# A change to a kernel

A Trainium2 kernel in raw Bass. Each change is traced through the code before it is run; then its result is given, and at the end why.

## The inputs

From the reference program:

~~~python
kernel_name = 'mk_flamingo_gated_d4_seqx_r4_7f114c'
~~~

The reference program's inputs, by name, type and shape:

~~~text
x: float32 [8, 512, 256]
ctx_1024: float32 [8, 512, 256]
itok_BxS2_0_2047: int32 [8, 512]
mask_BxS2_ik0: int32 [8, 512]
g_xattn: float32 [4]
g_ffn: float32 [4]
L0_xattn_Wq: float32 [256, 256]
L0_xattn_bq: float32 [256]
L0_xattn_Wk: float32 [256, 256]
L0_xattn_bk: float32 [256]
L0_xattn_Wv: float32 [256, 256]
L0_xattn_bv: float32 [256]
L0_xattn_Er: float32 [512, 16]
L0_ffn_w_gate: float32 [768, 256]
L0_ffn_w_up: float32 [768, 256]
L0_ffn_w_down: float32 [256, 768]
L1_xattn_Wq: float32 [256, 256]
L1_xattn_Wkv: float32 [256, 512]
L1_xattn_Wproj: float32 [256, 256]
L1_xattn_bproj: float32 [256]
L1_ffn_router_w: float32 [16, 256]
L1_ffn_correction_bias: float32 [16]
L1_ffn_gate_w: float32 [16, 256, 64]
L1_ffn_up_w: float32 [16, 256, 64]
L1_ffn_down_w: float32 [16, 64, 256]
L1_ffn_shared_gate_w: float32 [512, 256]
L1_ffn_shared_up_w: float32 [512, 256]
L1_ffn_shared_down_w: float32 [256, 512]
L2_xattn_igate_w: float32 [8, 768]
L2_xattn_igate_b: float32 [8]
L2_xattn_fgate_w: float32 [8, 768]
L2_xattn_fgate_b: float32 [8]
L2_xattn_ln_scale: float32 [256]
L2_ffn_wqkv: float32 [2, 256, 1536]
L2_ffn_q_scale: float32 [2, 64]
L2_ffn_k_scale: float32 [2, 64]
L2_ffn_wo: float32 [2, 512, 256]
L2_ffn_ln_g: float32 [2, 256]
L2_ffn_ln_b: float32 [2, 256]
L2_ffn_w1: float32 [2, 256, 1364]
L2_ffn_b1: float32 [2, 1364]
L2_ffn_w2: float32 [2, 682, 256]
L2_ffn_b2: float32 [2, 256]
L3_xattn_Wq: float32 [256, 256]
L3_xattn_bq: float32 [256]
L3_xattn_Wk: float32 [256, 256]
L3_xattn_bk: float32 [256]
L3_xattn_Wv: float32 [256, 256]
L3_xattn_bv: float32 [256]
L3_xattn_Wo: float32 [256, 256]
L3_xattn_bo: float32 [256]
L3_ffn_router_prob: float32 [4, 512, 4]
L3_ffn_norm_w: float32 [256]
L3_ffn_norm_b: float32 [256]
L3_ffn_q_w: float32 [256, 256]
L3_ffn_q_b: float32 [256]
L3_ffn_k_w: float32 [256, 256]
L3_ffn_k_b: float32 [256]
L3_ffn_v_w: float32 [256, 256]
L3_ffn_v_b: float32 [256]
L3_ffn_o_w: float32 [256, 256]
L3_ffn_o_b: float32 [256]
~~~

## The kernel

This version passes the check below. Parts that the changes do not touch are left out, as marked.

~~~python
import math
from contextlib import ExitStack, contextmanager
import concourse.bass as bass
from concourse import mybir
STAGES = (0, 1, 2, 3, 4, 5, 6, 7)
F32 = mybir.dt.float32
BF16 = mybir.dt.bfloat16
F32R = mybir.dt.float32r
ALU = mybir.AluOpType
ACT = mybir.ActivationFunctionType
AX = mybir.AxisListType
P = 128
NB = 8
S = 512
D = 256
NT = S // P
TT = NB * NT
KT = D // P
TOK = NB * S
BIG = 1.0e30
LN_EPS = 1e-5
ds = bass.ds
TERMS = ((1, 1), (2, 1), (3, 1), (1, 2), (2, 2), (1, 3))
def alone(eng):
    eng.nop(nofuse=True)
class Chain:
    def __init__(self, eng, sem):
        self.eng, self.sem, self.base, self.n = eng, sem, 0, 0
    def at(self, base):
        self.base, self.n = base, 0
# ... lines 31 to 34 left out
    def wait(self, n=None):
        self.eng.wait_ge(self.sem, self.base + (self.n if n is None else n))
# ... lines 37 to 42 left out
def phase(nc, name, sems):
    with ExitStack() as ctx:
        got = {s: nc.alloc_semaphore(f"{name}_{s}") for s in sems.split()}
        def sb(what, shape, dt=F32):
            return ctx.enter_context(nc.sbuf_tensor(f"{name}_{what}", shape, dt))
        def ps(what, shape, dt=F32):
            return ctx.enter_context(nc.psum_tensor(f"{name}_{what}", shape, dt))
        yield got, sb, ps
    nc.clear_and_free_semaphores(list(got.values()))
    nc.all_engine_barrier()
def w_view(w):
    return w.rearrange("(k p) n -> p k n", p=P)
def constants(nc, G, a):
    with phase(nc, "const", "loaded ones stored done") as (s, sb, ps):
# ... lines 57 to 59 left out
        with nc.Block() as block:
            @block.sync
            def _(sp):
                sp.dma_start(G.X[:, :, :], a["x"].rearrange("b (t p) d -> p (b t) d", p=P)).then_inc(s["loaded"], 16)
# ... lines 64 to 90 left out
def qkv(nc, G, name, src, jobs, weights, vjob, qdst, ctx=None, affine=None, tile_k=None, nlog=0):
# ... lines 92 to 96 left out
    turned = sorted({j[0] for j in jobs})
    scaled = sorted({(j[3], j[4]) for j in jobs if j[3] and j[4] != 1.0})
    with phase(nc, name, "w c0 c1 c_free stats rstd xn xn_free xt_ps xt_ps_free xt xt_free "
               "job job_free q32 q32_free parts parts_st0 parts_st1 parts_st2 parts_st3 wt v v_free v_sb v_st0 v_st1 dvc poolc actc") as (s, sb, ps):
        W = {k: sb(k, shape) for k, (view, shape) in weights.items()}
        Wt = {k: sb(f"{k}_turned", weights[k][1]) for k in turned}
        xn = sb("xn", [P, 2, NT, D])
        xT = sb("xT", [P, 2, KT, S])
# ... lines 105 to 120 left out
        with nc.Block() as block:
            @block.sync
            def _(sp):
# ... lines 124 to 133 left out
                def load(b, p):
                    if ctx is not None:
                        sp.wait_ge(s["c_free"], b + 1)
                        sp.dma_start(cT[:, p], ctx.rearrange("(k p) t -> p k t", p=P)[:, :, ds(b * S, S)]).then_inc(s[f"c{p}"], 16)
# ... lines 138 to 218 left out
            def _(act):
# ... lines 220 to 227 left out
                with act.Fori(0, NB // 2) as it:
                    for p in range(2):
# ... lines 230 to 232 left out
                        for k in range(KT):
                            if affine:
                                last = nc.scalar.activation(xT[:, p, k, :], xps[:, k, :], ACT.Identity,
                                                            scale=W[affine[0]][:, k:k + 1], bias=W[affine[1]][:, k:k + 1])
# ... lines 237 to 313 left out
def split_qkv(nc, G, name, src, jobs, weights, vjob, ctx=None, affine=None, tile_k=None):
    nj = len(jobs)
    scaled = sorted({(j[0], j[4]) for j in jobs if j[4] != 1.0} | {(j[3], j[4]) for j in jobs if j[3] and j[4] != 1.0})
    vw, vsrc, vb, vdst, H, DH = vjob
    VT = NT // 2
    with phase(nc, name, "w ws c0 c1 c_free stats rstd xn xn_free xt_ps xt_ps_free xt xt_free "
               "job job_free hi lo v v_free v_sb ones st0 st1 st2 st3 v_st0 v_st1 dvc poolc") as (s, sb, ps):
        W = {k: sb(k, shape) for k, (view, shape) in weights.items()}
        xn = sb("xn", [P, 2, NT, D])
        xT = sb("xT", [P, 2, KT, S])
# ... lines 324 to 341 left out
                def load(b, p):
                    if ctx is not None:
                        sp.wait_ge(s["c_free"], b + 1)
                        sp.dma_start(cT[:, p], ctx.rearrange("(k p) t -> p k t", p=P)[:, :, ds(b * S, S)]).then_inc(s[f"c{p}"], 16)
# ... lines 346 to 525 left out
def grouped_attention(nc, G, name, qs, ks, vs, H, DH, odst, sums, maskrow=None):
# ... lines 527 to 543 left out
    HL = HF // NG
# ... lines 545 to 547 left out
    with phase(nc, name, "qk00 qk01 qk02 qk03 qk10 qk11 qk12 qk13 v0 v1 ones0 ones1 score maxed split shift_cp shift_in0 shift_in1 tscore expo pv o_free o_st0 o_st1 poolc") as (s, sb, ps):
        Q = sb("Q", [P, 2, HF, S])
        K = sb("K", [P, 2, HF, S])
# ... lines 551 to 569 left out
        with nc.Block() as block:
# ... lines 571 to 723 left out
            def _(pool):
# ... lines 725 to 729 left out
                def load(p, g, b):
                    cols = slice(g * HL, (g + 1) * HL)
                    sem = s[f"qk{p}{g}"]
                    for r in range(RP):
                        o = r * ROW
                        for dst, order, src in ((Q, (0, 0, 1), qs), (K, (0, 1, 0), ks)):
                            for i, part in enumerate(order):
                                pool.dma_start(dst[o + i * DH:o + (i + 1) * DH, p, cols], rows(src, part, r, g, b)).then_inc(sem, 16)
                        if maskrow is not None:
                            pool.dma_start(K[o + KS:o + KS + 1, p, cols], maskrow[ds(b, 1), :].unsqueeze(1).broadcast_to([1, HL, S])).then_inc(sem, 16)
                def values(p, b):
                    pool.dma_start(V[:, p], vs.rearrange("(t p) h d -> p t h d", p=P)[:, ds(b * NT, NT)]).then_inc(s[f"v{p}"], 16)
                def split(G1, slot, part):
# ... lines 743 to 745 left out
                    hi, lo = mparts[:, part, :, 0, :], mparts[:, part, :, 1, :]
# ... lines 747 to 779 left out
            def _(act):
                def shift(G1, slot, bank, at=None, free=None):
# ... lines 782 to 786 left out
                    nc.scalar.copy(ssb[:, slot, :].bitcast(F32R), bps[0:2 * HG, bank, :]).then_inc(s["shift_cp"], 1)
# ... lines 788 to 813 left out
def outproj(nc, G, name, src, w, shape, bias, gate, onto, also=None, tile_k=None, sums=None, H=16):
    KO = shape[1]
# ... lines 816 to 818 left out
    XR = 3
    with phase(nc, name, "sums0 sums1 inv high halves h_st0 h_st1 rows0 rows1 w wh wl sel both b gb o0 o1 o2 r xn xh xl y y_add added biased") as (s, sb, ps):
        W = sb("W", shape)
# ... lines 822 to 825 left out
        rows = sb("rows", [2 * H, NB, S])
        one = sb("one", [2 * H, H])
        sel = sb("sel", [2 * H, KO, P])
        xT = sb("xT", [P, XR, KO, S])
        xn = sb("xn", [P, 2, KO, S])
        xh = sb("xh", [P, 2, KO, S])
        xl = sb("xl", [P, 2, KO, S])
        B = sb("B", [P, D])
        rps = ps("rps", [P, RB, S])
# ... lines 835 to 841 stand in the diff
            if n > 0:
                eng.wait_ge(s[what], n)
        def terms(p, t):
            ks = tile_k(t) if tile_k else [(k, P) for k in range(KO)]
            m = min(D, sum(r for _, r in ks))
            cols = slice(t * P, (t + 1) * P)
            return m, [(x[0:r, p, k, cols], y[0:r, k, 0:m]) for k, r in ks for x, y in ((xh, Wh), (xh, Wl), (xl, Wh))]
        with nc.Block() as block:
            @block.sync
            def _(sp):
                def load(b):
                    if b >= XR:
                        sp.wait_ge(s["xn"], (b - XR + 1) * KO)
                    sp.dma_start(xT[:, b % XR], src.rearrange("(k p) t -> p k t", p=P)[:, :, b * S:(b + 1) * S]).then_inc(s[f"o{b % XR}"], 16)
                def totals(i):
                    x, y = PARTS[i]
                    sp.dma_start(rs[:, x:y, :], sums[x:y].rearrange("b h t -> b (h t)").rearrange("b (p c) -> p b c", p=P)).then_inc(s[f"sums{i}"], 16)
                def spread(i):
                    x, y = PARTS[i]
                    sp.wait_ge(s["halves"], i + 1)
                    for v in range(2):
                        sp.dma_start(stored[x:y, v].rearrange("b (p c) -> p b c", p=P), halves[:, x:y, v, :]).then_inc(s[f"h_st{i}"], 16)
                def collect(i):
                    x, y = PARTS[i]
# ... lines 866 to 889 stand in the diff
                def project(b):
                    pe.wait_ge(s["xl"], b + 1)
                    for v in range(2):
                        wait(pe, "y_add", (b - 2) * 2 + v + 1)
                        for t in (2 * v, 2 * v + 1):
                            m, pairs = terms(b % 2, t)
                            o = yps[:, b % 2 * 2 + v, (t % 2) * D:(t % 2) * D + m]
                            for i, (x, y) in enumerate(pairs):
# ... lines 898 to 900 left out
                spread(0)
                pe.wait_ge(s["wl"], 1)
                for b in range(NB):
                    if b + 1 < NB:
                        spread(b + 1)
                    project(b)
            @block.scalar
            def _(act):
                act.wait_ge(s["w"], 16)
                nc.scalar.copy(fast(Wh[:, :, :]), W[:, :, :]).then_inc(s["wh"], 1)
                for b in range(NB):
                    wait(act, "y", (b - 1) * 2)
                    for k in range(KO):
                        act.wait_ge(s["xn"], b * KO + k + 1)
                        nc.scalar.copy(fast(xh[:, b % 2, k, :]), xn[:, b % 2, k, :]).then_inc(s["xh"], 1)
            @block.gpsimd
            def _(pool):
                nc.gpsimd.tensor_tensor(one[:, :], G.ident[0:2 * H, 0:H], G.ident[0:2 * H, H:2 * H], ALU.add).then_inc(s["both"], 1)
                pool.wait_ge(s["both"], 1)
                nc.gpsimd.tensor_copy(fast(sel[:, :, :].rearrange("h k (n r) -> h (k n) r", r=DH)), one[:, :].unsqueeze(2).broadcast_to([2 * H, H, DH])).then_inc(s["sel"], 1)
                pool.wait_ge(s["wh"], 1)
                nc.gpsimd.tensor_tensor(fast(Wl[:, :, :]), W[:, :, :], Wh[:, :, :], ALU.subtract).then_inc(s["wl"], 1)
# ... lines 923 to 939 left out
            def _(dve):
# ... lines 941 to 948 left out
                def scale(b):
# ... lines 950 to 954 left out
                def lower(b):
                    dve.wait_ge(s["xh"], (b + 1) * KO)
                    wait(dve, "y", (b - 1) * 2)
                    nc.vector.tensor_tensor(fast(xl[:, b % 2]), xn[:, b % 2], xh[:, b % 2], ALU.subtract).then_inc(s["xl"], 1)
# ... lines 959 to 989 left out
def normalise(nc, G, name, src, dst, absmax=None):
# ... lines 991 to 1049 left out
                nc.vector.tensor_copy(f[:, :], m[:, :]).then_inc(s["dvc"], 1)
                dve.wait_ge(s["dvc"], 1)
                nc.vector.tensor_scalar(o[:, :].bitcast(F32R), f[:, :], 0.0, -BIG, ALU.is_equal, ALU.mult).then_inc(s["cast"], 1)
MAGIC = 12582912.0
def turn(nc, G, name, src, dst, quant=None):
    with phase(nc, name, "ready turned copied dvc") as (s, sb, ps):
        rows = sb("rows", [P, 2, NT, D])
        xps = ps("xps", [P, 2, KT, S])
        with nc.Block() as block:
            @block.vector
            def _(dve):
                ch = Chain(dve, s["dvc"])
                with dve.Fori(0, NB // 2) as it:
                    for p in range(2):
# ... lines 1064 to 1067 left out
                        if quant is not None:
                            ch.link(nc.vector.tensor_scalar(rows[:, p], x, G.quant[:, quant, 1:2], MAGIC, ALU.mult, ALU.add))
                            nc.vector.tensor_scalar(rows[:, p], rows[:, p], MAGIC, G.quant[:, quant, 0:1], ALU.subtract, ALU.mult).then_inc(s["ready"], 1)
                        else:
                            ch.mark(nc.vector.tensor_copy(rows[:, p], x))
                            ch.wait()
                            dve.sem_inc(s["ready"], 1)
            @block.tensor
            def _(pe):
                pe.sem_inc(s["turned"], 2)
                with pe.Fori(0, NB // 2) as it:
                    for p in range(2):
                        b = it * 2 + p
                        pe.wait_ge(s["ready"], b + 1)
                        pe.wait_ge(s["copied"], b + 1)
# ... lines 1083 to 1087 left out
            def _(act):
                act.sem_inc(s["copied"], 2)
                with act.Fori(0, NB // 2) as it:
                    for p in range(2):
                        b = it * 2 + p
                        act.wait_ge(s["turned"], b + 3)
                        for k in range(KT):
                            last = nc.scalar.copy(dst[:, k, ds(b * S, S)], xps[:, p, k, :])
                        last.then_inc(s["copied"], 1)
def grid(nc, G, name, maxima, what):
    with phase(nc, name, "mx all dvc") as (s, sb, ps):
        m = sb("m", [P, len(maxima)])
        g = sb("g", [P, len(maxima)])
        with nc.Block() as block:
            @block.vector
            def _(dve):
                ch = Chain(dve, s["dvc"])
                for i, x in enumerate(maxima):
                    last = nc.vector.tensor_reduce(m[:, i:i + 1], x, AX.X, ALU.max)
                last.then_inc(s["mx"], 1)
                dve.wait_ge(s["all"], 1)
                for i, q in enumerate(what):
                    ch.link(nc.vector.tensor_scalar(G.quant[:, q, 0:1], g[:, i:i + 1], 1.0 / 32767.0, 1e-12, ALU.mult, ALU.max))
                    nc.vector.reciprocal(G.quant[:, q, 1:2], G.quant[:, q, 0:1])
            @block.gpsimd
# ... lines 1113 to 1131 stand in the diff
                dve.wait_ge(s["w"], 48)
                flat = raw[:, :].rearrange("p w n k -> p (w n) k")
                a2, s2, i2 = (x[:, :].rearrange("p w n -> p (w n)") for x in (amax, sc, inv))
                ch.link(nc.vector.tensor_reduce(a2, flat, AX.X, ALU.max, apply_absolute_value=True))
                ch.link(nc.vector.tensor_scalar(s2, a2, 1.0 / 7.0, 1e-12, ALU.mult, ALU.max))
                ch.link(nc.vector.reciprocal(i2, s2))
                ch.link(nc.vector.tensor_tensor(flat, flat, i2.unsqueeze(2).broadcast_to([P, 3 * NBK, 32]), ALU.mult))
                ch.link(nc.vector.tensor_scalar(flat, flat, MAGIC, None, ALU.add))
# ... lines 1140 to 1167 stand in the diff
    with ExitStack() as ctx:
# ... lines 1169 to 1219 stand in the diff
            return act_[:, :, ds(i * S + x * W2, W2)] if not isinstance(i, int) else act_[:, :, i * S + x * W2:i * S + (x + 1) * W2]
        with phase(nc, "f1b", "set pre r sig weighed") as (s, psb, ps):
            sg = psb("sg", [P, 2, FT, W2])
            magic = psb("magic", [P, 1])
            with nc.Block() as block:
                @block.vector
                def _(dve):
                    def rounded(i):
                        for x in range(2):
# ... lines 1229 to 1246 stand in the diff
                    with dve.Fori(0, NB - 1) as i:
                        rounded(i + 1)
                        weigh(i)
                    weigh(NB - 1)
                @block.scalar
                def _(act):
                    def scaled(i):
                        for x in range(2):
                            nc.scalar.activation(half(i, x), half(i, x), ACT.Identity, scale=G.quant[:, 2, 1:2], bias=magic[:, 0:1]).then_inc(s["pre"], 1)
                    def sigmoid(i, before):
                        for x in range(2):
# ... lines 1258 to 1264 stand in the diff
                    scaled(1)
                    sigmoid(0, None)
                    with act.Fori(0, NB - 2) as i:
                        scaled(i + 2)
# ... lines 1269 to 1328 stand in the diff
            yps = ps("yps", [P, 4, S])
            with nc.Block() as block:
                @block.vector
                def _(dve):
                    ch = Chain(dve, s["dvc"])
                    dve.sem_inc(s["y_free"], 2)
                    g = G.gate[:, 4:5]
                    def grid_rows(i, c):
                        x = act_[:, :, ds(i * S + c * (S // 2), S // 2)]
                        dve.wait_ge(s["h_free"], i * 2 + c + 1)
                        ch.link(nc.vector.tensor_scalar(h[:, c], x, G.quant[:, 4, 1:2], MAGIC, ALU.mult, ALU.add))
                        nc.vector.tensor_scalar(h[:, c], h[:, c], MAGIC, G.quant[:, 4, 0:1], ALU.subtract, ALU.mult).then_inc(s["h"], 1)
                    def add(i, c):
                        dve.wait_ge(s["y"], i * 2 + c + 1)
                        x = G.X[:, ds(i * NT + c * 2, 2), :].rearrange("p t d -> p (t d)")
# ... lines 1344 to 1368 left out
def route(nc, G, name, xT, rw, bias, comb_rows):
    E, GR, EPG, TOPG, TOPK = 16, 4, 4, 2, 4
    QT = TT // 4
    with phase(nc, name, "w lg lg_cp lt sc comb ct ct_cp out dvc") as (s, sb, ps):
# ... lines 1373 to 1375 left out
        before = sb("before", [P, E, E])
# ... lines 1377 to 1380 left out
        hi = sb("hi", [P, TT, GR, 2])
        lo = sb("lo", [P, TT, GR, 2])
# ... lines 1383 to 1475 left out
def gated_mlp(nc, G, name, front, wg, wu, wd, NF, func, onto, gate, bg=None, bu=None, bd=None, comb=None, routed=0):
    shift = isinstance(front, tuple)
    LAG, HR = 3, 4
    with phase(nc, name, "w0 w1 whi wlo small in0 in1 zero stats rstd xn xt_ps x32 xh xl hid c0 c1 c2 c3 "
# ... lines 1480 to 1484 left out
        def chunks():
# ... lines 1486 to 1488 left out
            for half in range(2):
                lo, hi = half * NF // 2, (half + 1) * NF // 2
# ... lines 1491 to 1504 left out
        gl = sb("gl", [P, 3, S])
# ... lines 1506 to 1508 left out
        xh = sb("xh", [P, 2, KT, S])
        xl = sb("xl", [P, 2, KT, S])
# ... lines 1511 to 1517 left out
            rows = sb("rows", [P, 2, NT, D // 2])
# ... lines 1519 to 1524 left out
        gps = ps("gps", [P, 2, S])
        ups = ps("ups", [P, 2, S])
# ... lines 1527 to 1533 left out
        def fast(x):
            return x.bitcast(F32R)
# ... lines 1536 to 1566 left out
        with nc.Block() as block:
# ... lines 1568 to 1600 left out
            def _(pool):
# ... lines 1602 to 1611 left out
                def lower(b, p):
                    pool.wait_ge(s["xh"], b + 1)
                    alone(pool)
                    x = x32[:, :, :] if shift else front[:, :, ds(b * S, S)]
                    nc.gpsimd.tensor_tensor(fast(xl[:, p]), x, xh[:, p], ALU.subtract).then_inc(s["xl"], 1)
# ... lines 1617 to 1713 left out
                def upper(b, p):
                    if shift:
                        act.wait_ge(s["xt_ps"], b + 1)
                        if not isinstance(b, int) or b > 0:
                            alone(act)
                            act.wait_ge(s["xl"], b)
                        for k in range(KT):
                            last = nc.scalar.activation(x32[:, k, :], spare(p, k), ACT.Identity, scale=aff[:, 0, k:k + 1], bias=aff[:, 1, k:k + 1])
                        last.then_inc(s["x32"], 1)
                        act.wait_ge(s["x32"], b + 1)
                    if not isinstance(b, int) or b > 1:
                        alone(act)
                        act.wait_ge(s["u"], (b - 1) * NF)
                    x = x32[:, :, :] if shift else front[:, :, ds(b * S, S)]
                    nc.scalar.copy(fast(xh[:, p]), x).then_inc(s["xh"], 1)
# ... lines 1729 to 1808 left out
                    nc.vector.tensor_tensor(fast(hl[:, m_slot(p, m), :]), h32[:, m % 2, :], hh[:, m_slot(p, m), :], ALU.subtract).then_inc(s["lo"], 1)
# ... lines 1810 to 1844 left out
    for lo, hi in ((0, 112), (112, P - 1)):
# ... lines 1846 to 1859 left out
        xh = sb("xh", [P, 2, KT, S])
        xl = sb("xl", [P, 2, KT, S])
# ... lines 1862 to 1880 left out
        def fast(x):
            return x.bitcast(F32R)
# ... lines 1883 to 2000 left out
                act.sem_inc(s["copied"], 2)
                act.sem_inc(s["turned"], 2)
                def upper(b, p):
                    act.wait_ge(s["xt_ps"], b + 1)
                    nc.scalar.copy(fast(xh[:, p]), xps[:, :, :]).then_inc(s["xh"], 1)
# ... lines 2006 to 2068 left out
                def lower(b, p):
                    dve.wait_ge(s["xh"], b + 1)
                    nc.vector.tensor_tensor(fast(xl[:, p]), xps[:, :, :], xh[:, p], ALU.subtract).then_inc(s["xl"], 1)
# ... lines 2072 to 2074 left out
                    nc.vector.tensor_tensor(fast(Wl[:, :, part]), stage[:, :, part], Wh[:, :, part], ALU.subtract).then_inc(s["wl"], 1)
# ... lines 2076 to 2119 left out
                def scaled(at):
                    p, it, b, u = at
                    i, t, n = u % 2, u // 2, b * NU + u
                    dve.wait_ge(s["rot"], n + 1 + 2)
                    alone(dve)
                    dve.wait_ge(s["rn"], b * NT + t + 1)
                    alone(dve)
                    dve.wait_ge(s["tp"], n - 1 + NU)
                    nc.vector.tensor_tensor(heads(rot[:, :]), heads(straight[:, u, :]),
                                            rn[:, ds(b * NT + t, 1), H:2 * H].rearrange("p o h -> p (o h)").unsqueeze(2).broadcast_to([P, H, DH]),
                                            ALU.mult).then_inc(s["scaled"], 1)
# ... lines 2131 to 2160 left out
                dve.sem_inc(s["scaled"], NT)
# ... lines 2162 to 2171 left out
def cell_gates(nc, G, name, xT, a, Mrow, gT, eT):
    H = 8
    NH = NB * H
    with phase(nc, name, "w c0 c1 gi raw lay lin ex ln sc m_st tp tp_cp dvc actc") as (s, sb, ps):
        W = sb("W", [P, 6, 2 * H])
        bias = sb("bias", [2 * H, 1])
        cT = sb("cT", [P, 2, KT, S])
        raw = sb("raw", [2 * H, TOK])
# ... lines 2180 to 2185 left out
        gps = ps("gps", [P, 2, S])
# ... lines 2187 to 2253 left out
def cell(nc, G, name, xT, ctx, Mrow, gT, eT, ln_scale, gate):
# ... lines 2255 to 2263 left out
    HH = H // 2
    KR = 3 * DH
    RING = 3
    PARTS = 6 * HH * 16
    with phase(nc, name, "w c0 c1 qh kh ql kl parts0 parts1 vt vcp vones m0 m1 m2 diag d score ct zero pv kept turned lg den0 den1 den2 normed bn stats held rstd centred out tri tri0") as (s, sb, ps):
# ... lines 2269 to 2273 left out
        Q = sb("Q", [KR, 2, HH, S])
        K = sb("K", [KR, 2, HH, S])
# ... lines 2276 to 2291 left out
        def fast(x):
            return x.bitcast(F32R)
# ... lines 2294 to 2357 left out
                def spread(b):
                    pool.wait_ge(s["stats"], b + 1)
                    alone(pool)
                    wait(pool, "out", b)
                    nc.gpsimd.tensor_scalar(var[:, :], mv[:, :, 1], LN_EPS, None, ALU.add).then_inc(s["held"], 1)
                    pool.wait_ge(s["held"], b + 1)
                    nc.gpsimd.tensor_tensor(rstd[:, :], var[:, :], G.mhalf[:, 0:NT], ALU.pow).then_inc(s["rstd"], 1)
# ... lines 2365 to 2555 left out
def windowed_attention(nc, G, name, qs, ks, vs, rn, wo, onto):
# ... lines 2557 to 2559 left out
    W = 2 * P
    lds = " ".join(f"ld{p}{j}" for p in range(2) for j in range(NPAIR))
    with phase(nc, name, lds + " hi split v0 v1 wo wh wl mask score least bias expo recip normed turned cp pv upper lower y y_add poolc") as (s, sb, ps):
        Q = sb("Q", [P, 2, 2, NPAIR, S])
# ... lines 2564 to 2583 left out
        def fast(x):
            return x.bitcast(F32R)
# ... lines 2586 to 2626 left out
                def load(p, j, b):
                    for x, src in ((Q, qs), (K, ks)):
                        pool.dma_start(x[:, p, 1, j, :], src[j * P:(j + 1) * P, ds(b * S, S)]).then_inc(s[f"ld{p}{j}"], 16)
# ... lines 2630 to 2640 left out
                def batch(p, b, it, more):
                    for j in range(NPAIR):
                        pool.wait_ge(s["score"], b * NU + (j + 1) * 2)
                        alone(pool)
                        if more:
                            load(p, j, b + 2)
                        split(1 - p, j, b + 1, it + p)
# ... lines 2648 to 2745 left out
                def upper(u):
                    act.wait_ge(s["pv"], u.g + 1 + 2)
                    alone(act)
                    act.wait_ge(s["y"], u.g + 1)
                    nc.scalar.copy(fast(oh[:, u.j % 2, :]), ops[:, u.j % 2, :]).then_inc(s["upper"], 1)
# ... lines 2751 to 2765 left out
                dve.sem_inc(s["turned"], 4)
                dve.sem_inc(s["lower"], 2)
# ... lines 2768 to 2772 left out
                nc.vector.tensor_tensor(fast(Wl[:, :, :]), stage, Wh[:, :, :], ALU.subtract).then_inc(s["wl"], 1)
# ... lines 2774 to 2800 left out
                def lower(u):
                    dve.wait_ge(s["upper"], u.g + 1)
                    alone(dve)
                    nc.vector.tensor_tensor(fast(ol[:, u.j % 2, :]), ops[:, u.j % 2, :], oh[:, u.j % 2, :], ALU.subtract).then_inc(s["lower"], 1)
# ... lines 2805 to 2850 left out
        rows = sb("rows", [P, RS, RW])
# ... lines 2852 to 2920 left out
                def load(b, r):
                    p = b % 2
                    if r < 2 * QH:
                        dst, src, what = ((Q, qs, "q"), (K, ks, "k"))[r // QH]
                        h = r % QH * (H // QH)
                        pool.dma_start(dst[:, p, h:h + H // QH, :], src.rearrange("r (d h) t -> (r d) h t", h=H)[:, h:h + H // QH, b * S:(b + 1) * S]).then_inc(s[f"{what}{p}"], 16)
                    else:
                        wait(pool, "vh", (b - 1) * NG)
                        pool.dma_start(V[:, p], vs.rearrange("(t p) (h d) -> p t h d", p=P, d=DH)[:, b * NT:(b + 1) * NT]).then_inc(s[f"v{p}"], 16)
# ... lines 2930 to 3071 left out
        rows = sb("rows", [P, 3, NT, D])
# ... lines 3073 to 3081 left out
                def copy(b):
                    dve.wait_ge(s["turned"], b + 1)
                    nc.vector.tensor_copy(dst[:, 0, b * S:(b + 1) * S], xps[:, b % 4, 0, :]).then_inc(s["copied_v"], 1)
# ... lines 3085 to 3108 left out
                def copy(b):
                    act.wait_ge(s["turned"], b + 1)
                    nc.scalar.copy(dst[:, 1, b * S:(b + 1) * S], xps[:, b % 4, 1, :]).then_inc(s["copied_a"], 1)
# ... lines 3112 to 3134 left out
    G = Globals()
    with ExitStack() as ctx:
        def sb(name, shape, dt=F32):
            return ctx.enter_context(nc.sbuf_tensor(name, shape, dt))
        def dram(name, shape, dt=F32):
            return nc.dram_tensor(name, shape, dt).ap()
        G.X = sb("stream", [P, TT, D])
        G.ident = sb("ident", [P, P])
        G.identb = sb("identb", [P, P], BF16)
        G.identr = sb("identr", [P, P])
        G.masks = sb("masks", [P, 3, P], BF16)
        G.gate = sb("gate", [P, 8])
        G.ones = sb("ones", [1, P])
        G.mhalf = sb("mhalf", [P, 32])
        qs = dram("q_terms", [6, D, TOK], BF16)
        ks = dram("k_terms", [6, D, TOK], BF16)
        G.vs = dram("values", [TOK, D])
        G.osT = dram("attended", [D, TOK])
        G.sums = dram("sums", [NB, 16, S])
        G.sums8 = dram("sums8", [NB, 8, S])
        G.qh = dram("q_halves", [2, D, TOK])
        G.kh = dram("k_halves", [2, D, TOK])
        G.one_row = dram("one_row", [1, S])
# ... lines 3158 to 3250 left out
    half = np.arange(0, DH, 2, dtype=np.float32)
# ... lines 3252 to 3254 left out
    base = ((half + 0.4 * DH) / (1.4 * DH)).astype(np.float32)
    power = ((t - S // 2) / (WINDOW // 2)).astype(np.float32)
    scale = (base[None, :] ** power[:, None]).astype(np.float32)
    cos, sin = np.cos(freqs), np.sin(freqs)
    turned = [np.concatenate(x, 1) for x in ((cos * scale, cos * scale), (-sin * scale, sin * scale), (cos / scale, cos / scale), (-sin / scale, sin / scale))]
# ... lines 3260 to 3280 left out
    half, full = arrays["L2_ffn_w2"].shape[1], 6 * P
# ... lines 3282 to 3301 left out
~~~

## The check

Each version is built for the chip and then run in the instruction-level simulator with its race detector on. The run must end, and the outputs must be finite and agree with the reference within bounds. A version can fail by a data race, a semaphore race, a deadlock, NaN or inf, wrong values, a read of memory that it has not written, or a refusal by the build. The simulator fills memory that was never written with NaN and refuses most reads of bytes that still belong to an earlier tile.

## Change 1, to the kernel above

~~~diff
--- before.py
+++ after.py
@@ -835,7 +835,7 @@
         yps = ps("yps", [P, 4, S])
         stored = nc.dram_tensor(f"{name}_inverse", [NB, 2, H * S], F32).ap()
         g = 1.0 if gate is None else G.gate[:, gate:gate + 1]
-        PARTS = ((0, 1), (1, NB))
+        PARTS = ((0, 2), (2, NB))
         def fast(x):
             return x.bitcast(F32R)
         def wait(eng, what, n):
@@ -866,24 +866,25 @@
                     sp.wait_ge(s[f"h_st{i}"], 32)
                     sp.dma_start(rows[:, x:y, :], stored[x:y].rearrange("b v (h t) -> (v h) b t", t=S)).then_inc(s[f"rows{i}"], 16)
                 totals(0)
+                load(0)
                 sp.dma_start(W[:, :, :], w).then_inc(s["w"], 16)
                 totals(1)
-                spread(0)
-                load(0)
-                collect(0)
                 if bias is not None:
                     sp.dma_start(B[:, :], bias.broadcast_to([P, D])).then_inc(s["b"], 16)
+                spread(0)
+                load(1)
+                collect(0)
                 spread(1)
-                load(1)
+                load(2)
                 collect(1)
-                load(2)
                 for b in range(XR, NB):
                     load(b)
             @block.tensor
             def _(pe):
                 def spread(b):
-                    if b < 2:
-                        pe.wait_ge(s[f"rows{b}"], 16)
+                    for i, (first, _) in enumerate(PARTS):
+                        if b == first:
+                            pe.wait_ge(s[f"rows{i}"], 16)
                     for k in range(KO):
                         wait(pe, "xn", (b - RB // KO) * KO + k + 1)
                         nc.tensor.matmul(rps[:, b % (RB // KO) * KO + k, :], fast(sel[:, k, :]), fast(rows[:, b, :]), start=True, stop=True).then_inc(s["r"], 1)
@@ -1113,19 +1114,29 @@
             def _(pool):
                 pool.wait_ge(s["mx"], 1)
                 nc.gpsimd.partition_all_reduce(g[:, :], m[:, :], P, bass.bass_isa.ReduceOp.max).then_inc(s["all"], 1)
-def dequantise(nc, G, name, wg, wu, wd, gT, uT, dT):
-    with phase(nc, name, "w ready turned copied dvc") as (s, sb, ps):
+def dequantise(nc, G, name, wg, wu, wd, gh, gl, uh, ul, dT, room):
+    with phase(nc, name, "w ready turned copied lower dvc") as (s, sb, ps):
         NBK = 48
-        raw = sb("raw", [P, 3, NBK, 32])
+        raw = room[:, 0:3 * NBK * 32].rearrange("p (w n k) -> p w n k", n=NBK, k=32)
         amax = sb("amax", [P, 3, NBK])
         sc = sb("sc", [P, 3, NBK])
         inv = sb("inv", [P, 3, NBK])
-        wps = ps("wps", [P, 2, S])
+        wps = ps("wps", [P, 4, S])
         with nc.Block() as block:
             @block.sync
             def _(sp):
                 for i, (w, n) in enumerate(((wg, 8), (wu, 8), (wd, 24))):
                     sp.dma_start(raw[:, i].rearrange("p (o n) k -> p o (n k)", n=n), w.rearrange("(o p) i -> p o i", p=P)).then_inc(s["w"], 16)
+            def turns():
+                for i, hi, lo in ((0, gh, gl), (1, uh, ul)):
+                    v = raw[:, i].rearrange("p (o n) k -> p o (n k)", n=8)
+                    for k in range(2):
+                        for o in (0, 3):
+                            cols = slice(o * P, (o + 3) * P)
+                            yield [v[:, o + m, k * P:(k + 1) * P] for m in range(3)], hi[:, k, cols], lo[:, k, cols]
+                v = raw[:, 2].rearrange("p (o n) k -> p o (n k)", n=24)
+                for k in (0, 2, 4):
+                    yield [v[:, o, m * P:(m + 1) * P] for m in (k, k + 1) for o in range(2)], dT[:, k:k + 2, :].rearrange("p k d -> p (k d)"), None
             @block.vector
             def _(dve):
                 ch = Chain(dve, s["dvc"])
@@ -1140,28 +1151,24 @@
                 ch.link(nc.vector.tensor_scalar(flat, flat, MAGIC, None, ALU.subtract))
                 ch.link(nc.vector.tensor_tensor(flat, flat, s2.unsqueeze(2).broadcast_to([P, 3 * NBK, 32]), ALU.mult))
                 dve.sem_inc(s["ready"], 1)
-            def turns():
-                for i, dst in ((0, gT), (1, uT)):
-                    v = raw[:, i].rearrange("p (o n) k -> p o (n k)", n=8)
-                    for o in range(6):
-                        for k in range(2):
-                            yield v[:, o, k * P:(k + 1) * P], dst[:, k, o * P:(o + 1) * P]
-                v = raw[:, 2].rearrange("p (o n) k -> p o (n k)", n=24)
-                for o in range(2):
-                    for k in range(6):
-                        yield v[:, o, k * P:(k + 1) * P], dT[:, k, o * P:(o + 1) * P]
+                for n, (srcs, hi, lo) in enumerate(turns()):
+                    if lo is not None:
+                        dve.wait_ge(s["copied"], n + 1)
+                        nc.vector.tensor_tensor(lo.bitcast(F32R), wps[:, n % 4, 0:len(srcs) * P], hi, ALU.subtract).then_inc(s["lower"], 1)
             @block.tensor
             def _(pe):
                 pe.wait_ge(s["ready"], 1)
-                for n, (src, dst) in enumerate(turns()):
-                    if n >= 2:
-                        pe.wait_ge(s["copied"], n - 1)
-                    nc.tensor.transpose(wps[:, n % 2, 0:P], src, G.ident[:, :]).then_inc(s["turned"], 1)
+                for n, (srcs, hi, lo) in enumerate(turns()):
+                    if n >= 4:
+                        pe.wait_ge(s["lower" if n - 4 < 8 else "copied"], n - 3)
+                    for m, src in enumerate(srcs):
+                        last = nc.tensor.transpose(wps[:, n % 4, m * P:(m + 1) * P], src, G.ident[:, :])
+                    last.then_inc(s["turned"], 1)
             @block.scalar
             def _(act):
-                for n, (src, dst) in enumerate(turns()):
+                for n, (srcs, hi, lo) in enumerate(turns()):
                     act.wait_ge(s["turned"], n + 1)
-                    nc.scalar.copy(dst, wps[:, n % 2, 0:P]).then_inc(s["copied"], 1)
+                    nc.scalar.copy(hi if lo is None else hi.bitcast(F32R), wps[:, n % 4, 0:len(srcs) * P]).then_inc(s["copied"], 1)
 def quantised_ffn(nc, G, a):
     FT = 6
     TOKS = NB * S
@@ -1169,51 +1176,84 @@
         def sb(name, shape, dt=F32):
             return ctx.enter_context(nc.sbuf_tensor(name, shape, dt))
         G.quant = sb("quant", [P, 5, 2])
-        gT = sb("gateT", [P, KT, FT * P])
-        uT = sb("upT", [P, KT, FT * P])
+        uparts = sb("upT", [P, 2, KT, FT * P])
         dT = sb("downT", [P, FT, D])
         mx = sb("mx", [P, 4, NB * FT])
         xT = sb("gridT", [P, KT, TOKS])
         act_ = sb("hidden", [P, FT, TOKS])
+        gates = ctx.enter_context(ExitStack())
+        gparts = gates.enter_context(nc.sbuf_tensor("gateT", [P, 2, KT, FT * P], F32))
+        gh, gl, uh, ul = gparts[:, 0], gparts[:, 1], uparts[:, 0], uparts[:, 1]
         Y = act_[:, 0:2, :].rearrange("p a (t d) -> p (a t) d", d=D)
-        dequantise(nc, G, "f1w", a["L0_ffn_w_gate"], a["L0_ffn_w_up"], a["L0_ffn_w_down"], gT, uT, dT)
+        dequantise(nc, G, "f1w", a["L0_ffn_w_gate"], a["L0_ffn_w_up"], a["L0_ffn_w_down"], gh, gl, uh, ul, dT, act_[:, 2:4, :].rearrange("p m t -> p (m t)"))
         normalise(nc, G, "f1n", G.X, Y, absmax=mx[:, 0, 0:TT])
         grid(nc, G, "f1g", [mx[:, 0, 0:TT]], [0])
         turn(nc, G, "f1t", Y, xT, quant=0)
-        with phase(nc, "f1a", "g u g_cp u_mx") as (s, psb, ps):
+        def fast(x):
+            return x.bitcast(F32R)
+        def triple(pe, s, o, wh, wl, xh, xl, b, m):
+            cols = slice(m * P, (m + 1) * P)
+            for i, (w, k) in enumerate(((wh, 0), (wl, 0), (wh, 1), (wl, 1))):
+                nc.tensor.matmul(o, fast(w[:, k, cols]), fast(xh[:, b % 2, k]), start=i == 0, stop=False)
+            for k in range(KT):
+                if m == 0:
+                    pe.wait_ge(s["lo"], b * KT + k + 1)
+                last = nc.tensor.matmul(o, fast(wh[:, k, cols]), fast(xl[:, (b * KT + k) % 3]), start=False, stop=k == KT - 1)
+            return last
+        def lower(dve, s, xh, xl, c):
+            b, k = divmod(c, KT)
+            if b < NB:
+                dve.wait_ge(s["hi"], b + 1)
+                if c >= 3:
+                    dve.wait_ge(s["u"], ((c - 3) // KT + 1) * FT)
+                nc.vector.tensor_tensor(fast(xl[:, c % 3]), xT[:, k, b * S:(b + 1) * S], xh[:, b % 2, k], ALU.subtract).then_inc(s["lo"], 1)
+        with phase(nc, "f1a", "hi lo g u g_cp g_mx u_mx") as (s, psb, ps):
+            xh = psb("xh", [P, 2, KT, S])
+            xl = psb("xl", [P, 3, S])
             gps = ps("gps", [P, 4, S])
             ups = ps("ups", [P, 4, S])
             with nc.Block() as block:
                 @block.tensor
                 def _(pe):
-                    with pe.Fori(0, NB) as b:
+                    for b in range(NB):
+                        pe.wait_ge(s["hi"], b + 1)
                         for m in range(FT):
                             n = b * FT + m
-                            pe.wait_ge(s["g_cp"], n + 1)
-                            for k in range(KT):
-                                last = nc.tensor.matmul(gps[:, m % 2, :], gT[:, k, m * P:(m + 1) * P], xT[:, k, ds(b * S, S)], start=k == 0, stop=k == 1)
-                            last.then_inc(s["g"], 1)
-                            pe.wait_ge(s["u_mx"], n + 1)
-                            for k in range(KT):
-                                last = nc.tensor.matmul(ups[:, m % 2, :], uT[:, k, m * P:(m + 1) * P], xT[:, k, ds(b * S, S)], start=k == 0, stop=k == 1)
-                            last.then_inc(s["u"], 1)
+                            if n >= 4:
+                                pe.wait_ge(s["g_cp"], n - 3)
+                            triple(pe, s, gps[:, n % 4, :], gh, gl, xh, xl, b, m).then_inc(s["g"], 1)
+                            if n >= 4:
+                                pe.wait_ge(s["u_mx"], n - 3)
+                            triple(pe, s, ups[:, n % 4, :], uh, ul, xh, xl, b, m).then_inc(s["u"], 1)
                 @block.scalar
                 def _(act):
-                    act.sem_inc(s["g_cp"], 2)
-                    with act.Fori(0, NB) as b:
+                    def upper(b):
+                        if b >= 2:
+                            act.wait_ge(s["u"], (b - 1) * FT)
+                        nc.scalar.copy(fast(xh[:, b % 2]), xT[:, :, b * S:(b + 1) * S]).then_inc(s["hi"], 1)
+                    upper(0)
+                    upper(1)
+                    for b in range(NB):
                         for m in range(FT):
-                            act.wait_ge(s["g"], b * FT + m + 1)
-                            nc.scalar.copy(act_[:, m, ds(b * S, S)], gps[:, m % 2, :]).then_inc(s["g_cp"], 1)
+                            n = b * FT + m
+                            act.wait_ge(s["g"], n + 1)
+                            nc.scalar.copy(act_[:, m, b * S:(b + 1) * S], gps[:, n % 4, :]).then_inc(s["g_cp"], 1)
+                            if m == 1 and 1 <= b < NB - 1:
+                                upper(b + 1)
                 @block.vector
                 def _(dve):
-                    dve.sem_inc(s["u_mx"], 2)
-                    with dve.Fori(0, NB) as b:
+                    for c in range(3):
+                        lower(dve, s, xh, xl, c)
+                    for b in range(NB):
                         for m in range(FT):
-                            dve.wait_ge(s["u"], b * FT + m + 1)
-                            nc.vector.tensor_reduce(mx[:, 1, ds(b * FT + m, 1)], ups[:, m % 2, :], AX.X, ALU.max, apply_absolute_value=True).then_inc(s["u_mx"], 1)
-                        dve.wait_ge(s["g_cp"], b * FT + FT + 2)
-                        alone(dve)
-                        nc.vector.tensor_reduce(mx[:, 2, ds(b, 1)], act_[:, :, ds(b * S, S)], AX.XY, ALU.max, apply_absolute_value=True)
+                            n = b * FT + m
+                            dve.wait_ge(s["u"], n + 1)
+                            nc.vector.tensor_reduce(mx[:, 1, n:n + 1], ups[:, n % 4, :], AX.X, ALU.max, apply_absolute_value=True).then_inc(s["u_mx"], 1)
+                        for c in (b * KT + 3, b * KT + 4):
+                            lower(dve, s, xh, xl, c)
+                        dve.wait_ge(s["g_cp"], (b + 1) * FT)
+                        nc.vector.tensor_reduce(mx[:, 2, b:b + 1], act_[:, :, b * S:(b + 1) * S], AX.XY, ALU.max, apply_absolute_value=True).then_inc(s["g_mx"], 1)
+        gates.close()
         grid(nc, G, "f1h", [mx[:, 1, :], mx[:, 2, 0:NB]], [1, 2])
         W2 = S // 2
         def half(i, x):
@@ -1229,18 +1269,15 @@
                             dve.wait_ge(s["pre"], i * 2 + x + 1)
                             nc.vector.tensor_scalar(half(i, x), half(i, x), MAGIC, G.quant[:, 2, 0:1], ALU.subtract, ALU.mult).then_inc(s["r"], 1)
                     def weigh(i):
-                        base = i * 8
+                        base = i * 6
                         for x in range(2):
                             dve.wait_ge(s["sig"], i * 2 + x + 1)
-                            nc.vector.tensor_scalar(sg[:, x], sg[:, x], 65536.0, MAGIC, ALU.mult, ALU.add).then_inc(s["weighed"], 1)
+                            nc.vector.tensor_scalar(sg[:, x], sg[:, x], 65535.0 / 65536.0, MAGIC / 65536.0, ALU.min, ALU.add).then_inc(s["weighed"], 1)
                         for x in range(2):
                             dve.wait_ge(s["weighed"], base + 1 + x)
-                            nc.vector.tensor_scalar(sg[:, x], sg[:, x], MAGIC, 65535.0, ALU.subtract, ALU.min).then_inc(s["weighed"], 1)
+                            nc.vector.scalar_tensor_tensor(half(i, x), sg[:, x], MAGIC / 65536.0, half(i, x), ALU.subtract, ALU.mult).then_inc(s["weighed"], 1)
                         for x in range(2):
                             dve.wait_ge(s["weighed"], base + 3 + x)
-                            nc.vector.scalar_tensor_tensor(half(i, x), sg[:, x], 1.0 / 65536.0, half(i, x), ALU.mult, ALU.mult).then_inc(s["weighed"], 1)
-                        for x in range(2):
-                            dve.wait_ge(s["weighed"], base + 5 + x)
                             nc.vector.tensor_reduce(mx[:, 3, ds(i * 2 + x, 1)], half(i, x), AX.XY, ALU.max, apply_absolute_value=True).then_inc(s["weighed"], 1)
                     nc.vector.memset(magic[:, :], MAGIC).then_inc(s["set"], 1)
                     rounded(0)
@@ -1258,7 +1295,7 @@
                             act.wait_ge(s["r"], i * 2 + x + 1)
                             if before is not None:
                                 alone(act)
-                                act.wait_ge(s["weighed"], before * 8 + 5 + x)
+                                act.wait_ge(s["weighed"], before * 6 + 3 + x)
                             nc.scalar.activation(sg[:, x], half(i, x), ACT.Sigmoid).then_inc(s["sig"], 1)
                     act.wait_ge(s["set"], 1)
                     scaled(0)
@@ -1269,60 +1306,78 @@
                         sigmoid(i + 1, i)
                     sigmoid(NB - 1, NB - 2)
         grid(nc, G, "f1i", [mx[:, 3, 0:2 * NB]], [3])
-        with phase(nc, "f1c", "u u_cp pre set whole product") as (s, psb, ps):
-            up = psb("up", [P, 2, FT, W2])
+        with phase(nc, "f1c", "hi lo u u_cp pre set whole product peak") as (s, psb, ps):
+            up = psb("up", [P, FT, S])
+            xh = psb("xh", [P, 2, KT, S])
+            xl = psb("xl", [P, 3, S])
             magic = psb("magic", [P, 1])
+            both = psb("both", [P, 1])
             ups = ps("ups", [P, 4, S])
+            def piece(b, x):
+                return act_[:, :, b * S + x * W2:b * S + (x + 1) * W2]
             with nc.Block() as block:
-                def slots(i, x, m):
-                    return (x * FT + m) % 4
                 @block.tensor
                 def _(pe):
-                    pe.sem_inc(s["u_cp"], 4)
-                    with pe.Fori(0, NB) as b:
-                        for x in range(2):
-                            for m in range(FT):
-                                pe.wait_ge(s["u_cp"], b * (2 * FT) + x * FT + m + 1)
-                                for k in range(KT):
-                                    last = nc.tensor.matmul(ups[:, slots(b, x, m), 0:W2], uT[:, k, m * P:(m + 1) * P], xT[:, k, ds(b * S + x * W2, W2)], start=k == 0, stop=k == 1)
-                                last.then_inc(s["u"], 1)
+                    for b in range(NB):
+                        pe.wait_ge(s["hi"], b + 1)
+                        for m in range(FT):
+                            n = b * FT + m
+                            if n >= 4:
+                                pe.wait_ge(s["u_cp"], n - 3)
+                            triple(pe, s, ups[:, n % 4, :], uh, ul, xh, xl, b, m).then_inc(s["u"], 1)
                 @block.scalar
                 def _(act):
-                    def batch(b, first=False):
+                    def upper(b):
+                        if b >= 2:
+                            act.wait_ge(s["u"], (b - 1) * FT)
+                        nc.scalar.copy(fast(xh[:, b % 2]), xT[:, :, b * S:(b + 1) * S]).then_inc(s["hi"], 1)
+                    def scaled(b):
                         for x in range(2):
-                            if not first:
-                                act.wait_ge(s["product"], b * 2 + x - 1)
-                                alone(act)
-                            for m in range(FT):
-                                act.wait_ge(s["u"], b * (2 * FT) + x * FT + m + 1)
-                                nc.scalar.activation(up[:, x, m, :], ups[:, slots(b, x, m), 0:W2], ACT.Identity, scale=G.quant[:, 1, 1:2], bias=magic[:, 0:1]).then_inc(s["u_cp"], 1)
-                            nc.scalar.activation(half(b, x), half(b, x), ACT.Identity, scale=G.quant[:, 3, 1:2], bias=magic[:, 0:1]).then_inc(s["pre"], 1)
+                            nc.scalar.activation(piece(b, x), piece(b, x), ACT.Identity, scale=G.quant[:, 3, 1:2], bias=magic[:, 0:1]).then_inc(s["pre"], 1)
+                    upper(0)
+                    upper(1)
                     act.wait_ge(s["set"], 1)
-                    batch(0, True)
-                    with act.Fori(0, NB - 1) as i:
-                        batch(i + 1)
+                    scaled(0)
+                    scaled(1)
+                    for b in range(NB):
+                        if b:
+                            act.wait_ge(s["product"], b * 2)
+                        for m in range(FT):
+                            n = b * FT + m
+                            act.wait_ge(s["u"], n + 1)
+                            nc.scalar.activation(up[:, m, :], ups[:, n % 4, :], ACT.Identity, scale=G.quant[:, 1, 1:2], bias=magic[:, 0:1]).then_inc(s["u_cp"], 1)
+                            if m == 1 and 1 <= b < NB - 1:
+                                upper(b + 1)
+                        if b + 2 < NB:
+                            scaled(b + 2)
                 @block.vector
                 def _(dve):
                     def largest(b, x):
                         dve.wait_ge(s["product"], b * 2 + x + 1)
-                        nc.vector.tensor_reduce(mx[:, 0, ds(b * 2 + x, 1)], half(b, x), AX.XY, ALU.max, apply_absolute_value=True)
-                    def batch(b, first=False):
+                        nc.vector.tensor_reduce(mx[:, 0, b * 2 + x:b * 2 + x + 1], piece(b, x), AX.XY, ALU.max, apply_absolute_value=True).then_inc(s["peak"], 1)
+                    nc.vector.memset(magic[:, :], MAGIC)
+                    nc.vector.tensor_tensor(both[:, :], G.quant[:, 1, 0:1], G.quant[:, 3, 0:1], ALU.mult).then_inc(s["set"], 1)
+                    dve.wait_ge(s["set"], 1)
+                    def whole(b, x):
+                        dve.wait_ge(s["pre"], b * 2 + x + 1)
+                        nc.vector.tensor_scalar(piece(b, x), piece(b, x), MAGIC, both[:, 0:1], ALU.subtract, ALU.mult).then_inc(s["whole"], 1)
+                    def product(b, x):
+                        dve.wait_ge(s["u_cp"], (b + 1) * FT)
+                        dve.wait_ge(s["whole"], b * 2 + x + 1)
+                        nc.vector.scalar_tensor_tensor(piece(b, x), up[:, :, x * W2:(x + 1) * W2], MAGIC, piece(b, x), ALU.subtract, ALU.mult).then_inc(s["product"], 1)
+                    for c in range(3):
+                        lower(dve, s, xh, xl, c)
+                    whole(0, 0)
+                    whole(0, 1)
+                    for b in range(NB):
+                        lower(dve, s, xh, xl, b * KT + 3)
+                        product(b, 0)
+                        product(b, 1)
                         for x in range(2):
-                            dve.wait_ge(s["u_cp"], b * (2 * FT) + x * FT + FT + 4)
-                            nc.vector.tensor_scalar(up[:, x], up[:, x], MAGIC, G.quant[:, 1, 0:1], ALU.subtract, ALU.mult)
-                            dve.wait_ge(s["pre"], b * 2 + x + 1)
-                            nc.vector.tensor_scalar(half(b, x), half(b, x), MAGIC, G.quant[:, 3, 0:1], ALU.subtract, ALU.mult).then_inc(s["whole"], 1)
-                            if x:
-                                largest(b, 0)
-                            elif not first:
-                                largest(b - 1, 1)
-                            dve.wait_ge(s["whole"], b * 2 + x + 1)
-                            nc.vector.tensor_tensor(half(b, x), half(b, x), up[:, x], ALU.mult).then_inc(s["product"], 1)
-                    nc.vector.memset(magic[:, :], MAGIC).then_inc(s["set"], 1)
-                    batch(0, True)
-                    with dve.Fori(0, NB - 1) as i:
-                        batch(i + 1)
-                    largest(NB - 1, 1)
+                            if b + 1 < NB:
+                                whole(b + 1, x)
+                            largest(b, x)
+                        lower(dve, s, xh, xl, b * KT + 4)
         grid(nc, G, "f1j", [mx[:, 0, 0:2 * NB]], [4])
         with phase(nc, "f1d", "h h_free y y_free dvc") as (s, psb, ps):
             h = psb("h", [P, 2, FT, S // 2])
~~~

### Trace

1. Hunks in order.
 - outproj: `PARTS` becomes `((0, 2), (2, NB))`. `load(0)` and the bias load move earlier. PE waits `rows{i}` at the first batch of a part.
 - dequantise: `raw` becomes a view of `room`, `wps` grows to 4 banks, and a `lower` semaphore is new. `turns()` now groups three or four transposes.
 - quantised_ffn: `gT`/`uT` become hi/lo pairs `gparts`/`uparts`, with `gates` closed after f1a.
 - f1a: unrolled, float32r triples, rings `xh` (2) and `xl` (3), semaphores hi, lo, g, u, g_cp, g_mx, u_mx.
 - f1b: `weigh` drops from 8 to 6 increments.
 - f1c: unrolled, one `up` buffer, `both`, and semaphores hi, lo, peak.

2. outproj. Are rows 0 and 1 landed before PE reads them? `collect(0)` fills `rows[:, 0:2, :]` and raises `rows0`. PE waits on it at b=0, and b=1 needs no more. At b=2 it waits `rows1`, which covers 2..7. `collect(i)` waits `h_st{i}` at 32, and two stores of 16 give that. `load(0)`, `load(1)` and `load(2)` have no wait, because b < XR. The sync queue blocks only on `halves` 1, `h_st0`, `halves` 2 and `h_st1`, as before. The producer of `halves` is left out (lines 923 to 948), so whether it follows `PARTS` cannot be read. The printed users do.

3. dequantise storage. `act_[:, 2:4, :]` flattened is 8192 floats and `raw` takes 4608 of them. The sync DMAs write raw, DVE waits `w` at 48, and PE waits `ready`. `Y` is `act_[:, 0:2]`, disjoint. f1a overwrites planes 2 and 3 only after later phase barriers.

4. dequantise ring. `turns()` yields 2*2*2 = 8 entries with a lo, then 3 without, so n = 0..10. At n=4 PE waits `lower` 1, so entry 0 has been copied by ACT and read by DVE, since DVE waits `copied` n+1. At n=10, n-4 = 6 < 8, so it waits `lower` 7, reachable out of 8. The `copied` arm is never taken. ACT and DVE read one bank in turn, never together. Three transposes fill 384 columns and four fill 512, one bank at most. The down order is m outer and o inner, which matches `p (k d)` with d = o*128 + column. The subtraction takes one PSUM input and one SBUF input, which the Trainium skill allows for VectorE. This closes.

5. Who writes `gh, gl, uh, ul`? ACT writes hi through an F32R bitcast and DVE writes lo the same way. The 8 entries cover k = 0, 1 and columns 0..383 and 384..767 of both weights. `dT` is filled for k = 0..5. All bytes are written.

6. f1a, PE and banks. `gps` and `ups` take 4+4 = 8 banks, all of PSUM. At n=4 PE waits `g_cp` 1 and `u_mx` 1, the readers of bank 0. The last, n=47, waits 44, and entry 43 is the prior user of bank 3. Each triple starts once, at i == 0, and stops at the last k. All six products accumulate in one bank, and no other group is open there. The moving width is 512.

7. f1a, ring reuse. `upper(b + 1)` runs at ACT block b, m=1, after `u` reaches b*6. For b=1 it writes slot 0 with u >= 6, so block 0 is finished. PE had waited `lo` 1 and 2 in that block, so DVE's read of `xh` slot 0 is also over. `lower` c=3 overwrites xl slot 0 (c=0, block 0) after u >= (0//2+1)*6 = 6. c=4 overwrites slot 1 after 6. c=5 overwrites slot 2 (c=2, block 1) after 12. All are right.

8. f1a, can it stall? After block 0, DVE does c=3 (hi >= 2, present) and c=4 (block 2, hi >= 3). hi 3 comes from `upper(2)` in ACT block 1 after g >= 8 and u >= 6. PE in block 1 needs lo 3 and 4, which c=2 and c=3 supply, and `u_mx` 3 for n=6, while DVE has already given 6. So g reaches 8 and ACT moves on. Block 5 is the same: c=14 waits hi 8, from `upper(7)` in ACT block 6, needing u >= 36. At block 6, c=15 serves block 7 and c=16 is skipped by `b < NB`. The final `g_cp` wait is 48, equal to the copies made. No cycle.

9. f1b. MAGIC/65536 = 192, where the fp32 spacing is 2^-16, so the add rounds as before. Clamping at 65535/65536 first gives the same result, as that value is on the grid. The base steps by 6: writes at base+1, +2, then the products at +3, +4, then the reductions at +5, +6. The sigmoid's `before * 6 + 3 + x` is exactly the product that last reads `sg[:, x]`. Closed.

10. f1c, values. `whole` gives (piece-MAGIC)*q1*q3, and `product` multiplies by (up-MAGIC). This is the old product regrouped. `set` rides on the second DVE instruction, and the VectorE queue is strict FIFO by the Trainium skill's PSUM page. The magic memset precedes it there, as grid's single `last.then_inc` does for several reductions. DVE itself waits `set` before using `both` as a scalar.

11. f1c, buffers. ACT block b waits product >= 2b before rewriting `up`. Product counts 2 a block, so block b-1 is done. `whole(b+1, x)` waits pre 2b+3+x, and `scaled(b+1)` was issued at the end of block b-1, or before the loop for b=0. The middle trip b=3: c=9 needs hi >= 5, from `upper(4)` in ACT block 3, whose product >= 6 is already met, and u >= 24, which PE reaches with u_cp 20. ACT gives that without DVE. c=10 needs hi 6, from ACT block 4 with product >= 8, and DVE has issued those products earlier. At b=7, c=17 and c=18 are skipped. No stall.

12. Space, in bytes per partition, against about 212,800. Printed globals: 32768+512+256+512+768+32+512+128 = 35488. FFN: 40+12288+6144+768+32768+98304 = 150312. The sum is 185800. f1a adds 12288+8192+6144 = 26624, giving 212424. f1c adds 12288+8192+6144+4+4 = 26632, giving 212432. That leaves about 400 bytes; rounding each small tensor to 32 or 64 bytes still fits. `gates.close()` frees gateT before f1c, when no phase is open above it. In f1n the normalise buffers are left out, with about 14,700 bytes available. Tensors in the left-out lines after 3158 could eat the margin, but none is printed.

13. Weighing. Ordering, ring reuse, PSUM turns and arithmetic all close. The remaining exposure is the narrow SBUF total, which fits by what is printed, and the hidden `halves` producer. The riskiest new access is the `xl` ring of three. It closes with `dve.wait_ge(s["u"], ((c - 3) // KT + 1) * FT)`. The forecast is a pass, with a build refusal for space as the main alternative.

Verdict before the run: it passes the check (chance of passing: 76 in 100).

### Result

The version passed the check. It also gave the right result on a Trainium2 chip.

## Why change 1 passed

A near version deadlocked:

~~~text
DeadlockException: Deadlock detected!
simulate(): machine quiescent with 29 timeline(s) still parked — deadlock:
  core 0 I-1963: parked on SemWait { wait: SyncWait { sync_type: semaphore, id: 103, ant_name: Some("f1c_u_cp"), wait_mode: sem_ge_imm, wait_value: Some(7), wait_reg: None }, receive_overhead_ns: 29 }
  core 0 I-2270: parked on SemWait { wait: SyncWait { sync_type: semaphore, id: 107, ant_name: Some("f1c_product"), wait_mode: sem_ge_imm, wait_value: Some(2), wait_reg: None }, receive_overhead_ns: 4 }
[cut]
~~~

From that version to this one (the hunks that bear on the fault; 4 others are left out):

~~~diff
--- before.py
+++ after.py
@@ -1370,7 +1371,6 @@
                     whole(0, 1)
                     for b in range(NB):
+                        lower(dve, s, xh, xl, b * KT + 3)
                         product(b, 0)
-                        for c in (b * KT + 3, b * KT + 4):
-                            lower(dve, s, xh, xl, c)
                         product(b, 1)
                         for x in range(2):
@@ -1378,4 +1378,5 @@
                                 whole(b + 1, x)
                             largest(b, x)
+                        lower(dve, s, xh, xl, b * KT + 4)
         grid(nc, G, "f1j", [mx[:, 0, 0:2 * NB]], [4])
         with phase(nc, "f1d", "h h_free y y_free dvc") as (s, psb, ps):
~~~

The easiest break is a cycle between ACT and DVE in f1c, with PE held up behind it. ACT may refill `up` only after `act.wait_ge(s["product"], b * 2)`, and it splits block b+1 later in that same block with `upper(b + 1)`. DVE's `lower` for c = 4 belongs to block 2, k = 0, so it needs `hi` 3, which only `upper(2)` in ACT block 1 gives, after `product` 2.

The near version put `for c in (b * KT + 3, b * KT + 4)` between `product(b, 0)` and `product(b, 1)`. At b = 0, DVE stood at `hi` 3 with `product` at 1. The message shows a `f1c_product` wait for 2, matching ACT block 1. It also shows `f1c_u_cp` for 7, matching PE at n = 10 (n - 3), while ACT had made 6. DVE's own wait falls in the cut part, so that leg is likely; the cycle itself follows from the code.

Here `lower(dve, s, xh, xl, b * KT + 4)` comes after both products of block b. `upper(b + 2)` needs `product` 2b+2, already issued, and `u` 6b+6, which PE can reach. The other half, c = 2b+3, needs `hi` b+2, from ACT block b or, at b = 0, from `upper(1)` before the loop, hence only `product` 2b, so it may go first. The rule comes from the code: a queue must not wait, ahead of an increment, for something that needs that increment.

The trace in hindsight. The forecast was right. Step 11 decided it: it put c = 10 behind `hi` 6 and `product` 8, with those products issued earlier, which is the order the near version broke. Step 13 named the `xl` ring as the riskiest access; the near run shows the `lower` and `product` order was the sharper risk.

Step 2 is false in "The sync queue blocks only on `halves` 1, `h_st0`, `halves` 2 and `h_st1`": `load(3)` to `load(7)` also wait on `xn`, from KO to 5*KO.

The pass settles the open doubts in step 2, where the producer of `halves` is left out, and in step 12, where left-out tensors could have used the roughly 400 bytes left in f1c.

To carry over. When a split or prefetch for a later block is moved into an in-order queue, trace what its wait needs from the other engines, and check that every increment they need from this queue is issued before it.
